# Radix sort inside the dense pass: building the digit one-hots on the scalar engine instead of the vector engine

A Trainium2 kernel in raw Bass, reviewed for correctness before it was run.

## The reference

~~~python
import numpy as np
import jax
import jax.numpy as jnp
def _softmax(x, axis=-1):
    return jax.nn.softmax(x, axis=axis)
def _gelu(x):
    return jax.nn.gelu(x, approximate=True)
def _silu(x):
    return jax.nn.silu(x)
def _sigmoid(x):
    return jax.nn.sigmoid(x)
def _layernorm(x, axis=-1, eps=1e-05):
    m = jnp.mean(x, axis=axis, keepdims=True)
    v = jnp.var(x, axis=axis, keepdims=True)
    return (x - m) / jnp.sqrt(v + eps)
def _scatter_add(tgt, idx, src, axis=0):
    return tgt.at[idx].add(src)
def _segment_sum(src, seg, n):
    return jax.ops.segment_sum(src, seg, n)
kernel_name = 'mk_gnn_resnorm_d4_gnn_r64_904304'
def setup_inputs(seed: int=0):
    np.random.seed(seed)
    _w = jnp.asarray
    def _rec_inputs():
        import jax
        import jax.numpy as jnp
        _gk = jax.random.key(seed)
        x = -0.000202 + 1 * jax.random.normal(jax.random.fold_in(_gk, 1), (100000, 128), jnp.float32)
        src = jax.random.randint(jax.random.fold_in(_gk, 2), (25000,), 0, 100000, jnp.int32)
        dst = jnp.minimum((100000 * jax.random.uniform(jax.random.fold_in(_gk, 3), (25000,)) ** 2.0).astype(jnp.int32), 99999)
        _o = jnp.argsort(dst, stable=True)
        src = src[_o]
        dst = dst[_o]
        edge_attr_128 = -8.16379e-05 + 0.999858 * jax.random.normal(jax.random.fold_in(_gk, 12), (25000, 128), jnp.float32)
        edge_type_8 = jax.random.randint(jax.random.fold_in(_gk, 14), (25000,), 0, 8, jnp.int32)
        edge_weight = jax.random.uniform(jax.random.fold_in(_gk, 15), (25000,), jnp.float32, 0.0, 1)
        return (x, src, dst, edge_attr_128, edge_type_8, edge_weight)
    x, src, dst, edge_attr_128, edge_type_8, edge_weight = _rec_inputs()
    def _L0_gnn_setup():
        import jax, jax.numpy as jnp
        import numpy as np
        N = 50000
        E = 10000
        IN_DIM = 128
        OUT_DIM = 128
        EPS = 1e-05
        key = jax.random.key(seed)
        k1, k2, k3, k4 = jax.random.split(key, 4)
        x = jax.random.normal(k1, (N, IN_DIM), dtype=jnp.float32)
        edge_index = jax.random.randint(k2, (2, E), 0, N, dtype=jnp.int64)
        W = jax.random.normal(k3, (OUT_DIM, IN_DIM), dtype=jnp.float32) * (1.0 / np.sqrt(IN_DIM))
        b = jax.random.normal(k4, (OUT_DIM,), dtype=jnp.float32) * 0.01
        gamma = jnp.ones((OUT_DIM,), dtype=jnp.float32)
        beta = jnp.zeros((OUT_DIM,), dtype=jnp.float32)
        return {'x': x, 'edge_index': edge_index, 'W': W, 'b': b, 'gamma': gamma, 'beta': beta}
    _L0_gnn_all = _L0_gnn_setup()
    _L0_gnn_in = {k: v for k, v in _L0_gnn_all.items() if k in ('W', 'b', 'gamma', 'beta')}
    del _L0_gnn_all
    def _L1_gnn_setup():
        import jax, jax.numpy as jnp
        import numpy as np
        N_NODES = 50000
        N_EDGES = 12500
        FEAT_DIM = 128
        EMB_DIM = 64
        NUM_RELS = 8
        key = jax.random.key(seed)
        k1, k2, k3, k4, k5, k6, k7 = jax.random.split(key, 7)
        inputs = jax.random.normal(k1, (N_NODES, FEAT_DIM), dtype=jnp.float32)
        src = jax.random.randint(k2, (N_EDGES,), 0, N_NODES, dtype=jnp.int32)
        dst = jax.random.randint(k3, (N_EDGES,), 0, N_NODES, dtype=jnp.int32)
        rel = jax.random.randint(k4, (N_EDGES,), 0, NUM_RELS, dtype=jnp.int32)
        rel_emb = jax.random.normal(k5, (NUM_RELS, EMB_DIM), dtype=jnp.float32)
        in_dim = 2 * FEAT_DIM + EMB_DIM
        bound = 1.0 / np.sqrt(in_dim)
        W = jax.random.uniform(k6, (FEAT_DIM, in_dim), minval=-bound, maxval=bound, dtype=jnp.float32)
        b = jax.random.uniform(k7, (FEAT_DIM,), minval=-bound, maxval=bound, dtype=jnp.float32)
        return {'inputs': inputs, 'rel_emb': rel_emb, 'W': W, 'b': b, 'src': src, 'dst': dst, 'rel': rel}
    _L1_gnn_all = _L1_gnn_setup()
    _L1_gnn_in = {k: v for k, v in _L1_gnn_all.items() if k in ('rel_emb', 'W', 'b')}
    del _L1_gnn_all
    def _L2_gnn_setup():
        import jax, jax.numpy as jnp
        import numpy as np
        NEG_SLOPE = 0.2
        key = jax.random.key(seed)
        ks = jax.random.split(key, 8)
        N, E, H = (50000, 12500, 128)
        node_attr = jax.random.normal(ks[0], (N, H), dtype=jnp.float32)
        edge_attr = jax.random.normal(ks[1], (E, H), dtype=jnp.float32)
        edge_index = jax.random.randint(ks[2], (2, E), 0, N, dtype=jnp.int64)
        lim_n = 1.0 / np.sqrt(H)
        W_node = jax.random.uniform(ks[3], (H, H), jnp.float32, -lim_n, lim_n)
        b_node = jax.random.uniform(ks[4], (H,), jnp.float32, -lim_n, lim_n)
        lim_e = 1.0 / np.sqrt(3 * H)
        W_edge = jax.random.uniform(ks[5], (3 * H, 1), jnp.float32, -lim_e, lim_e)
        b_edge = jax.random.uniform(ks[6], (1,), jnp.float32, -lim_e, lim_e)
        return {'node_attr': node_attr, 'edge_attr': edge_attr, 'edge_index': edge_index, 'num_nodes': N, 'W_node': W_node, 'b_node': b_node, 'W_edge': W_edge, 'b_edge': b_edge}
    _L2_gnn_all = _L2_gnn_setup()
    _L2_gnn_in = {k: v for k, v in _L2_gnn_all.items() if k in ('W_node', 'b_node', 'W_edge', 'b_edge')}
    del _L2_gnn_all
    def _L3_gnn_setup():
        import jax, jax.numpy as jnp
        import numpy as np
        N_NODES = 100000
        N_EDGES = 25000
        NFEAT = 128
        NHID = 64
        def _gcn_layer(h, src, dst, edge_weight, w, b, n_nodes):
            support = h @ w
            msgs = support[src] * edge_weight[:, None]
            agg = jax.ops.segment_sum(msgs, dst, num_segments=n_nodes)
            return agg + b
        key = jax.random.key(seed)
        ks = jax.random.split(key, 8)
        x = jax.random.normal(ks[0], (N_NODES, NFEAT), dtype=jnp.float32)
        src = jax.random.randint(ks[1], (N_EDGES,), 0, N_NODES, dtype=jnp.int32)
        dst = jax.random.randint(ks[2], (N_EDGES,), 0, N_NODES, dtype=jnp.int32)
        edge_weight = jax.random.uniform(ks[3], (N_EDGES,), dtype=jnp.float32)
        w1 = jax.random.normal(ks[4], (NFEAT, NHID), dtype=jnp.float32) * (1.0 / np.sqrt(NFEAT))
        b1 = jnp.zeros((NHID,), dtype=jnp.float32)
        w2 = jax.random.normal(ks[5], (NHID, 2 * NHID), dtype=jnp.float32) * (1.0 / np.sqrt(NHID))
        b2 = jnp.zeros((2 * NHID,), dtype=jnp.float32)
        return {'x': x, 'src': src, 'dst': dst, 'edge_weight': edge_weight, 'w1': w1, 'b1': b1, 'w2': w2, 'b2': b2}
    _L3_gnn_all = _L3_gnn_setup()
    _L3_gnn_in = {k: v for k, v in _L3_gnn_all.items() if k in ('w1', 'b1', 'w2', 'b2')}
    del _L3_gnn_all
    return {'x': x, 'src': src, 'dst': dst, 'edge_attr_128': edge_attr_128, 'edge_type_8': edge_type_8, 'edge_weight': edge_weight, 'L0_gnn_W': _L0_gnn_in['W'], 'L0_gnn_b': _L0_gnn_in['b'], 'L0_gnn_gamma': _L0_gnn_in['gamma'], 'L0_gnn_beta': _L0_gnn_in['beta'], 'L1_gnn_rel_emb': _L1_gnn_in['rel_emb'], 'L1_gnn_W': _L1_gnn_in['W'], 'L1_gnn_b': _L1_gnn_in['b'], 'L2_gnn_W_node': _L2_gnn_in['W_node'], 'L2_gnn_b_node': _L2_gnn_in['b_node'], 'L2_gnn_W_edge': _L2_gnn_in['W_edge'], 'L2_gnn_b_edge': _L2_gnn_in['b_edge'], 'L3_gnn_w1': _L3_gnn_in['w1'], 'L3_gnn_b1': _L3_gnn_in['b1'], 'L3_gnn_w2': _L3_gnn_in['w2'], 'L3_gnn_b2': _L3_gnn_in['b2']}
def reference(x, src, dst, edge_attr_128, edge_type_8, edge_weight, L0_gnn_W, L0_gnn_b, L0_gnn_gamma, L0_gnn_beta, L1_gnn_rel_emb, L1_gnn_W, L1_gnn_b, L2_gnn_W_node, L2_gnn_b_node, L2_gnn_W_edge, L2_gnn_b_edge, L3_gnn_w1, L3_gnn_b1, L3_gnn_w2, L3_gnn_b2):
    import jax
    import jax.numpy as jnp
    def _L0_gnn_ref(x, edge_index, W, b, gamma, beta):
        import jax, jax.numpy as jnp
        import numpy as np
        N = 50000
        E = 10000
        IN_DIM = 128
        OUT_DIM = 128
        EPS = 1e-05
        src, dst = (edge_index[0], edge_index[1])
        n = x.shape[0]
        agg = jax.ops.segment_sum(x[src], dst, num_segments=n)
        deg = jax.ops.segment_sum(jnp.ones(src.shape[0], dtype=x.dtype), dst, num_segments=n)
        deg = jnp.maximum(deg + 1.0, 1.0)[:, None]
        out = (x + agg) / deg
        out = out @ W.T + b
        mu = jnp.mean(out, axis=-1, keepdims=True)
        var = jnp.mean((out - mu) ** 2, axis=-1, keepdims=True)
        out = (out - mu) * jax.lax.rsqrt(var + EPS) * gamma + beta
        return jax.nn.relu(out)
    def _L1_gnn_ref(inputs, rel_emb, W, b, src, dst, rel):
        import jax, jax.numpy as jnp
        import numpy as np
        N_NODES = 50000
        N_EDGES = 12500
        FEAT_DIM = 128
        EMB_DIM = 64
        NUM_RELS = 8
        N, F = inputs.shape
        R = rel_emb.shape[0]
        triple = jnp.concatenate([inputs[src], inputs[dst], rel_emb[rel]], axis=-1)
        msg = triple @ W.T + b
        seg = rel.astype(jnp.int32) * N + dst.astype(jnp.int32)
        per_rel = jax.ops.segment_sum(msg, seg, num_segments=R * N)
        out = jnp.tanh(per_rel.reshape(R, N, F)).sum(axis=0)
        return out
    def _L2_gnn_ref(node_attr, edge_attr, edge_index, num_nodes, W_node, b_node, W_edge, b_edge):
        import jax, jax.numpy as jnp
        import numpy as np
        NEG_SLOPE = 0.2
        N, H = node_attr.shape
        src, dst = (edge_index[0], edge_index[1])
        h = node_attr @ W_node + b_node
        We, Ws, Wd = (W_edge[:H], W_edge[H:2 * H], W_edge[2 * H:])
        logits = (edge_attr @ We + h[src] @ Ws + h[dst] @ Wd + b_edge).reshape(-1)
        e = jax.nn.leaky_relu(logits, NEG_SLOPE)
        seg_max = jax.ops.segment_max(e, src, num_segments=N)
        exp_e = jnp.exp(e - seg_max[src])
        seg_sum = jax.ops.segment_sum(exp_e, src, num_segments=N)
        a = exp_e / seg_sum[src]
        agg = jax.ops.segment_sum(a[:, None] * h[dst], src, num_segments=N)
        return jax.nn.leaky_relu(h + agg, NEG_SLOPE)
    def _L3_gnn_ref(x, src, dst, edge_weight, w1, b1, w2, b2):
        import jax, jax.numpy as jnp
        import numpy as np
        N_NODES = 100000
        N_EDGES = 25000
        NFEAT = 128
        NHID = 64
        def _gcn_layer(h, src, dst, edge_weight, w, b, n_nodes):
            support = h @ w
            msgs = support[src] * edge_weight[:, None]
            agg = jax.ops.segment_sum(msgs, dst, num_segments=n_nodes)
            return agg + b
        n = x.shape[0]
        h = jax.nn.sigmoid(_gcn_layer(x, src, dst, edge_weight, w1, b1, n))
        out = jax.nn.sigmoid(_gcn_layer(h, src, dst, edge_weight, w2, b2, n))
        return out
    edge_index = jnp.stack([src, dst])
    x = _layernorm(x + _L0_gnn_ref(x, edge_index, L0_gnn_W, L0_gnn_b, L0_gnn_gamma, L0_gnn_beta), axis=-1)
    x = _layernorm(x + _L1_gnn_ref(x, L1_gnn_rel_emb, L1_gnn_W, L1_gnn_b, src, dst, edge_type_8), axis=-1)
    x = _layernorm(x + _L2_gnn_ref(x, edge_attr_128, edge_index, 100000, L2_gnn_W_node, L2_gnn_b_node, L2_gnn_W_edge, L2_gnn_b_edge), axis=-1)
    x = _layernorm(x + _L3_gnn_ref(x, src, dst, edge_weight, L3_gnn_w1, L3_gnn_b1, L3_gnn_w2, L3_gnn_b2), axis=-1)
    return x
_drawn_inputs = setup_inputs
def setup_inputs(seed=0):
    import zlib
    import numpy as np
    out = dict(_drawn_inputs(seed))
    spreads = {'L0_gnn_gamma': (1.0, 0.2),
     'L0_gnn_beta': (0.0, 0.1),
     'L3_gnn_b1': (0.0, 0.8),
     'L3_gnn_b2': (0.0, 0.339)}
    factors = {'edge_attr_128': 8.0,
     'edge_weight': 3.453,
     'L0_gnn_b': 7.084,
     'L1_gnn_b': 3.587,
     'L2_gnn_W_edge': 7.878,
     'L3_gnn_w1': 8.0}
    for name, (base, spread) in spreads.items():
        noise = np.random.default_rng([zlib.crc32(name.encode()), seed]).standard_normal(out[name].shape)
        drawn = base * np.exp(spread * noise) if base else spread * noise
        out[name] = jnp.asarray(drawn.astype(out[name].dtype))
    for name, factor in factors.items():
        out[name] = (out[name] * factor).astype(out[name].dtype)
    return out
~~~

## The kernel before

This version passed the check below.

Parts that the change does not touch are left out, as marked.

~~~python
import concourse.bass as bass
from concourse import mybir
from contextlib import ExitStack
F32 = mybir.dt.float32
BF16 = mybir.dt.bfloat16
FP16 = mybir.dt.float16
I32 = mybir.dt.int32
ALU = mybir.AluOpType
ACT = mybir.ActivationFunctionType
AX = mybir.AxisListType
P = 125
R = P + 1
K = 8
Q = 4
D = 128
HID = 64
RELS = 8
LOW_BITS = 9
BINS = 1 << LOW_BITS
EPS = 1e-5
SLOPE = 0.2
FAR = 1 << 20
COLS = 8
SRC, DST, REL, WEIGHT, LOGIT = range(5)
class Chain:
    def __init__(self, engine, sem, turn=0, steps=0, before=0, held=None):
        self.engine, self.sem, self.base, self.steps, self.n = engine, sem, turn * steps + before, steps, 0
        self.held = held
# ... lines 29 to 39 left out
class Kernel:
# ... lines 41 to 50 left out
    def sb(self, name, shape, dt=F32):
        return self.ctx.enter_context(self.nc.sbuf_tensor(name, shape, dt))
    def sort_sb(self, name, shape, dt=F32):
        return self.sorting.enter_context(self.nc.sbuf_tensor(name, shape, dt))
    def semaphore(self, name):
# ... lines 56 to 60 left out
        s = free.pop(0) if free else self.nc.alloc_semaphore(name)
        self.in_use.append((kind, s))
        return s
    def queue(self, name, added):
        if name not in self.queues:
            self.queues[name] = Queue(self.nc.alloc_semaphore(name))
# ... lines 67 to 78 left out
    def dram(self, name, shape, dt=F32):
        return self.nc.dram_tensor(name, shape, dt, kind="Internal").ap()
# ... lines 81 to 86 left out
def prepare(k):
# ... lines 88 to 113 left out
    with ExitStack() as own:
        def sb(name, shape, dt=F32):
            return own.enter_context(nc.sbuf_tensor(name, shape, dt))
        def sem(name):
            return k.semaphore((name))
# ... lines 119 to 141 left out
        ps = own.enter_context(nc.psum_tensor("ps", [D, 8, 512], F32))
# ... lines 143 to 151 left out
        LOADS = 20
# ... lines 153 to 257 left out
def edge_table(k):
# ... lines 259 to 264 left out
    with ExitStack() as own:
        def sb(name, shape, dt=F32):
            return own.enter_context(nc.sbuf_tensor(name, shape, dt))
        def sem(name):
            return k.semaphore((name))
# ... lines 270 to 281 left out
        count = own.enter_context(nc.psum_tensor("count", [1, 4, 512], F32))
# ... lines 283 to 292 left out
        with nc.Block() as block:
            @block.sync
            def _(sp):
# ... lines 296 to 301 left out
                with sp.Fori(0, k.turns) as i:
                    sp.wait_ge(attr_used, i * K)
                    sp.dma_start(attr[:, :, :], attr_rows[:, bass.ds(i * K, K), :]).then_inc(attr_loaded, 16)
                sp.wait_ge(guards, 32)
            @block.gpsimd
# ... lines 307 to 318 left out
            def _(pe):
                pe.wait_ge(steps, 1)
                with pe.Fori(0, k.tiles // 2) as i:
                    for t in range(2):
                        for m in range(4):
                            pe.wait_ge(onehots, i * 8 + t * 4 + m + 1)
                            nc.tensor.matmul(count[:, m, :], ones_col[:, :], onehot[:, t * 4 + m, :], start=False,
                                             stop=True, skip_group_check=True).then_inc(counted, 1)
            @block.vector
            def _(dve):
# ... lines 329 to 343 left out
                with dve.Fori(0, k.turns) as i:
# ... lines 345 to 353 left out
                    for t in range(K):
                        for m in range(4):
# ... lines 356 to 359 left out
                            v.tensor_scalar(onehot[:, (t % 2) * 4 + m, :], k.bins[:, :],
                                            dig[:, m, bass.ds(i * K + t, 1)], None,
                                            ALU.is_equal).then_inc(onehots, 1)
                dve.wait_ge(counted, k.tiles * 4)
                c.done(v.tensor_copy(seen[:, :, :], count[:, :, :]))
# ... lines 365 to 371 left out
class Norms:
# ... lines 373 to 376 left out
    def moments(self, c, b, s):
# ... lines 378 to 384 left out
        return ins
    def root(self, act, which=""):
        def step(i, b):
            self.flow.wait(act, "mv" + which, i, b)
            self.k.nc.scalar.activation(self.std[b][:, :], self.mv[b][:, :, 1], ACT.Sqrt,
                                        bias=self.k.eps1[0:self.rows, :]).then_inc(self.flow.on["std" + which], 1)
        return step
    def shift(self, dve, which=""):
# ... lines 393 to 423 left out
class Flow:
# ... lines 425 to 431 left out
    def sb(self, what, shape, dt=F32):
        return self.own.enter_context(self.k.nc.sbuf_tensor(f"{self.name}_{what}", shape, dt))
# ... lines 434 to 437 left out
    def ps(self, what, shape, copies=1):
        some = [self.own.enter_context(self.k.nc.psum_tensor(f"{self.name}_{what}{n}", shape, F32))
                for n in range(copies)]
        return [some[b % copies] for b in range(self.slots)]
    def sem(self, what):
        return self.k.semaphore(f"{self.name}_{what}")
    def sems(self, *names):
        for n in names:
            self.on[n] = self.sem(n)
    def norms(self, rows, tiles):
        return Norms(self, rows, tiles)
    def item(self, i, b):
        return i * self.slots + b
    def wait(self, engine, event, i, b, back=0, per=1, part=1):
        if isinstance(event, str):
            event = self.on[event]
        value = (self.item(i, b) - back) * per + part
        if isinstance(value, int):
            value = min(value, self.items * per)
        if not isinstance(value, int) or value > 0:
            engine.wait_ge(event, value)
    def arrived(self, engine, sem, i, amount=16, before=0):
        value = (i + (1 - before)) * amount
        if isinstance(sem, Queue):
            sem, value = sem.sem, value + sem.before
        if not isinstance(value, int) or value > 0:
            engine.wait_ge(sem, value)
# ... lines 465 to 472 left out
    def hold(self, engine):
        engine.sem_inc(self.holder(engine), 1)
    def run(self, engine, steps, parts=1, begin=None, before=None, beside=None):
        lag = self.stages // self.slots
        def turn(i, part=0, first=False, last=False):
            ahead = before(part) if before and not last else {}
            after = beside(part) if beside and not last else {}
            for tau in range(self.stages):
                slot, stage = divmod(tau, lag)
# ... lines 482 to 485 left out
                    if stage < 0:
                        stage, back = stage + self.stages, 1
                    if stage in steps and not (back and first) and not (not back and last):
                        steps[stage](i - back, b)
                slot, stage = divmod(tau, lag)
                if stage in after:
                    after[stage](i, slot)
        for part in range(parts):
            start, end = part * self.turns // parts, (part + 1) * self.turns // parts
            if begin:
                begin(part)
            if part == 0:
                turn(0, first=True)
                turn(1)
                start = 2
            with engine.Fori(start, end) as i:
                turn(i, part)
        turn(self.turns, last=True)
class Radix:
    def __init__(self, k, fl, own):
        self.k, self.fl = k, fl
        nc = k.nc
        def sb(what, shape, dt=F32):
            return own.enter_context(nc.sbuf_tensor(f"radix_{what}", shape, dt))
        assert fl.turns % 4 == 0 and fl.slots % 2 == 0 and k.tiles * 4 == fl.items * Q
        self.part_turns = fl.turns // 4
        self.onehot = sb("onehot", [P, 2 * Q, BINS], BF16)
        self.picked = sb("picked", [P, 2, BINS])
        self.place = fl.each("place", [P, Q])
        self.place_i = fl.each("place_i", [P, Q], I32)
        self.payload = fl.each("payload", [P, Q, COLS])
        self.rows = sb("rows", [P, k.tiles, COLS])
        self.high = sb("high", [P, 2, k.tiles], I32)
        self.highf = sb("highf", [P, k.tiles])
        self.rank = own.enter_context(nc.psum_tensor("radix_rank", [P, 2, 512], F32))
        self.scattered = [k.queue(f"scattered_0_{b}", fl.turns * Q * 16) for b in range(fl.slots)]
        self.rows_loaded, self.digit_steps = fl.sem("rows_loaded"), fl.sem("digit_steps")
        fl.sems("onehots", "ranked", "read", "based", "placed")
        self.tables = (k.by_src1, k.by_src, k.by_dst1, k.by_dst)
    def tile(self, part, i, b):
        return (i - part * self.part_turns) * (self.fl.slots * Q) + b * Q
    def load_rows(self, sp, part):
        if part % 2:
            for b in range(self.fl.slots):
                self.fl.arrived(sp, self.scattered[b], part * self.part_turns - 1, Q * 16)
            sp.dma_start(self.rows[:, :, :], self.tables[part - 1][1:self.k.E + 1, :].rearrange("(t p) w -> p t w", p=P)
                         ).then_inc(self.rows_loaded, 16)
    def first_rows(self, pe, part):
        if part:
            pe.wait_ge(self.fl.on["read"], part * self.k.tiles)
        pe.wait_ge(self.fl.on["based"], part + 1)
        for bank in range(2):
            self.k.nc.tensor.matmul(self.rank[:, bank, :], self.k.ones_row[:, 0:P], self.k.base[:, part, :],
                                    start=True, stop=True, skip_group_check=True)
    def count(self, pe, h):
        def add(bank, mask, slot):
            return self.k.nc.tensor.matmul(self.rank[:, bank, :], self.k.below[:, mask, :], self.onehot[:, slot, :],
                                           start=False, stop=True, skip_group_check=True)
        def step(i, b):
            fl = self.fl
            for t in (2 * h, 2 * h + 1):
                at = (b % 2) * Q + t
                fl.wait(pe, "read", i, b, per=Q, part=t - 1)
                add(t % 2, 1, (at - 2) % (2 * Q))
                add(t % 2, 2, (at - 1) % (2 * Q))
                fl.wait(pe, "onehots", i, b, per=Q, part=t + 1)
                add(t % 2, 0, at).then_inc(fl.on["ranked"], 1)
        return step
    def digits(self, dve, part):
        v, k, fl = self.k.nc.vector, self.k, self.fl
        if part:
            dve.wait_ge(fl.on["ranked"], part * k.tiles)
        v.memset(self.onehot[:, 2 * Q - 2:, :], 0.0).then_inc(fl.on["based"], 1)
        if part % 2:
            c = Chain(dve, self.digit_steps, part // 2, 3)
            dve.wait_ge(self.rows_loaded, 16 * (part // 2 + 1))
            c.done(v.tensor_copy(self.high[:, 0, :], self.rows[:, :, SRC if part == 1 else DST]))
            c.done(v.tensor_scalar(self.high[:, 1, :], self.high[:, 0, :], LOW_BITS, None, ALU.logical_shift_right))
            c.done(v.tensor_copy(self.highf[:, :], self.high[:, 1, :]))
            c.close()
    def mark(self, dve, part):
        digits = self.highf[:, :] if part % 2 else self.k.digits[:, part // 2, :]
        def step(i, b):
            for t in range(Q):
                self.fl.wait(dve, "ranked", i, b, per=Q, part=t - 5)
                self.k.nc.vector.tensor_scalar(self.onehot[:, (b % 2) * Q + t, :], self.k.bins[:, :],
                                               digits[:, bass.ds(self.tile(part, i, b) + t, 1)], None,
                                               ALU.is_equal).then_inc(self.fl.on["onehots"], 1)
        return step
    def pick(self, dve, part, h):
        v, fl = self.k.nc.vector, self.fl
        rows = self.rows if part % 2 else self.k.edges
        def step(i, b):
            c = fl.chain(dve, f"v_pick{h}", i, b, 2 + h)
            for t in (2 * h, 2 * h + 1):
                fl.wait(dve, "ranked", i, b, per=Q, part=t + 1)
                c.done(v.tensor_tensor_reduce(out=self.picked[:, t % 2, :], in0=self.rank[:, t % 2, :],
                                              in1=self.onehot[:, (b % 2) * Q + t, :], scale=1.0, scalar=0.0,
                                              op0=ALU.mult, op1=ALU.add, accum_out=self.place[b][:, t:t + 1]))
                dve.sem_inc(fl.on["read"], 1)
            if h:
                fl.arrived(dve, self.scattered[b], i, Q * 16, before=1)
                v.tensor_copy(self.payload[b][:, :, :], rows[:, bass.ds(self.tile(part, i, b), Q), :])
                c.done(v.tensor_copy(self.place_i[b][:, :], self.place[b][:, :]))
                dve.sem_inc(fl.on["placed"], 1)
            c.close()
        return step
    def scatter(self, pool, part):
        def step(i, b):
            self.fl.wait(pool, "placed", i, b)
            self.fl.hold(pool)
            for t in range(Q):
                self.k.nc.gpsimd.indirect_dma_start(
                    self.tables[part], bass.IndirectOffsetOnAxis(ap=self.place_i[b][:, t:t + 1], axis=0),
                    self.payload[b][:, t, :], None).then_inc(self.scattered[b].sem, 16)
        return step
# ... lines 602 to 604 left out
def dense(k):
# ... lines 606 to 619 left out
    h1_stored = fl.sem("h1_stored")
    fl.sems("t", "c", "o", "square", "std0", "o_read", "summed", "mv", "std", "nm", "x1", "x2", "t2", "c2", "o2", "relu", "summed3",
            "mv3", "std3", "nm3", "x3", "s4", "mv4", "std4", "nm4", "x4")
    radix = Radix(k, fl, fl.own)
    def rows(table, i, b):
        group = table[bass.ds((i * 5 + b // 2) * (P * K), P * K), :].rearrange("(p j) d -> p j d", p=P)
        return group[:, (b % 2) * Q:(b % 2) * Q + Q, :]
    with nc.Block() as block:
        @block.gpsimd
        def _(pool):
            def norm2(i, b):
                fl.wait(pool, "nm", i, b)
                fl.arrived(pool, x23_stored[b], i, 32, before=1)
                fl.hold(pool)
                for j in range(Q):
# ... lines 635 to 637 left out
            def norm3(i, b):
# ... lines 639 to 645 left out
                nc.gpsimd.tensor_tensor(s4[b][:, :, :], x3[b], k.sig2B[0:P, :].unsqueeze(1).to_broadcast([P, Q, D]),
                                        ALU.add).then_inc(fl.on["s4"], 1)
            fl.run(pool, {10: norm2, 18: norm3}, 4, beside=lambda part: {2: radix.scatter(pool, part)})
            radix.landed(pool)
        @block.sync
        def _(sp):
            def load(i, b):
                fl.arrived(sp, out_stored[b], i, 32, before=1)
                fl.hold(sp)
                halves(sp, x[b], rows(k.arg["x"], i, b), x_loaded[b])
            def store_h1(i, b):
                if b % 2 == 0:
                    sp.dma_start(k.h1[bass.ds((i * 5 + b // 2) * (P * K), P * K), :].rearrange("(p j) d -> p (j d)", p=P),
                                 k.sig1B[:, :]).then_inc(h1_stored, 16)
            def store_x1(i, b):
# ... lines 661 to 671 left out
            fl.run(sp, {0: load, 1: store_h1, 11: store_x1, 19: store_x23, 26: store_out}, 4,
                   begin=lambda part: radix.load_rows(sp, part))
            for b in range(fl.slots):
                for stored in (x1_stored, x23_stored, out_stored):
# ... lines 676 to 678 left out
        def _(pe):
# ... lines 680 to 699 left out
            fl.run(pe, {3: transpose, 5: layer0, 11: transpose2, 13: layer2}, 4,
                   begin=lambda part: radix.first_rows(pe, part),
                   beside=lambda part: {0: radix.count(pe, 0), 1: radix.count(pe, 1)})
        @block.scalar
        def _(act):
# ... lines 705 to 709 left out
            def variance0(i, b):
                fl.wait(act, "o", i, b)
                fl.wait(act, "summed", i, b, back=fl.slots)
                for j in range(Q):
                    a.activation(junk[b][:, :], O[b][:, j // 2, j % 2, 0:D], ACT.Square,
                                 accum_out=ss[b][:, j:j + 1]).then_inc(fl.on["square"], 1)
                    fl.wait(act, "square", i, b, per=Q, part=j + 1)
                a.activation(std0[b][:, :], ss[b][:, :], ACT.Sqrt, bias=k.eps1[0:P, :],
                             scale=1.0 / D).then_inc(fl.on["std0"], 1)
            def root1(i, b):
                fl.wait(act, "mv", i, b)
                a.activation(norm.std[b][:, :], norm.mv[b][:, :, 1], ACT.Sqrt, bias=k.eps1[0:P, :])
                a.activation(std2[b][:, :], norm.mv[b][:, :, 1], ACT.Sqrt, bias=k.eps2[0:P, :],
                             scale=1.0 + EPS).then_inc(fl.on["std"], 1)
            def norm1(i, b):
                fl.wait(act, "nm", i, b)
                fl.arrived(act, x1_stored[b], i, 32, before=1)
                normalise(k, x1[b], s[b], norm.rs[b], norm.nm[b]).then_inc(fl.on["x1"], 1)
            def copy2(i, b):
                fl.wait(act, "t2", i, b)
                fl.wait(act, "o2", i, b, back=2)
                a.activation(x2T[b][:, :, 0:P], T2[b][:, :, 0:P], ACT.Copy).then_inc(fl.on["c2"], 1)
            def relu(i, b):
                fl.wait(act, "o2", i, b)
                a.activation(pairs(s4[b]), O2[b][:, :, :, 0:D], ACT.Relu).then_inc(fl.on["relu"], 1)
            def norm4(i, b):
                fl.wait(act, "nm4", i, b)
                fl.arrived(act, out_stored[b], i, 32, before=1)
                normalise(k, x4[b], s4[b], norm.rs[b], norm.nm[b]).then_inc(fl.on["x4"], 1)
            fl.run(act, {4: copy, 6: variance0, 8: root1, 10: norm1, 12: copy2, 14: relu, 16: norm.root(act, "3"),
                         21: norm.root(act, "4"), 24: norm4}, 4)
        @block.vector
        def _(dve):
            v = nc.vector
            def sum1(i, b):
                c = fl.chain(dve, "v_sum1", i, b, 4)
                fl.wait(dve, "std0", i, b)
                fl.wait(dve, "x2", i, b, back=fl.slots)
                c.done(v.reciprocal(rs0[b][:, :], std0[b][:, :]))
                for j in range(Q):
                    ins = v.scalar_tensor_tensor(s[b][:, j, :], O[b][:, j // 2, j % 2, D:], rs0[b][:, j:j + 1],
                                                 k.betaB[0:P, :], ALU.mult, ALU.add)
                c.done(ins)
                dve.sem_inc(fl.on["o_read"], 1)
                c.done(v.scalar_tensor_tensor(s[b][:, :, :], s[b][:, :, :], 0.0, x[b][:, :, :], ALU.max, ALU.add))
                dve.sem_inc(fl.on["summed"], 1)
                norm.moments(c, b, s[b]).then_inc(fl.on["mv"], 1)
                c.close()
            def shift1(i, b):
                c = fl.chain(dve, "v_shift1", i, b, 1)
                fl.wait(dve, "std", i, b)
                v.reciprocal(norm.rs[b][:, :], norm.std[b][:, :])
                c.done(v.reciprocal(rs2[b][:, :], std2[b][:, :]))
                for nm, rs in ((norm.nm, norm.rs), (nm2, rs2)):
                    ins = v.scalar_tensor_tensor(nm[b][:, :], norm.mv[b][:, :, 0], -1.0, rs[b][:, :], ALU.mult, ALU.mult)
                ins.then_inc(fl.on["nm"], 1)
            def sum3(i, b):
                c = fl.chain(dve, "v_sum3", i, b, 2)
                fl.wait(dve, "relu", i, b)
                c.done(v.tensor_tensor(pairs(s3[b]), O2[b][:, :, :, D:], pairs(s4[b]), ALU.add))
                dve.sem_inc(fl.on["summed3"], 1)
                norm.moments(c, b, s3[b]).then_inc(fl.on["mv3"], 1)
                c.close()
            def sum4(i, b):
                c = fl.chain(dve, "v_sum4", i, b, 1)
                fl.wait(dve, "s4", i, b)
                norm.moments(c, b, s4[b]).then_inc(fl.on["mv4"], 1)
                c.close()
            fl.run(dve, {7: sum1, 9: shift1, 15: sum3, 17: norm.shift(dve, "3"), 20: sum4, 23: norm.shift(dve, "4")}, 4,
                   begin=lambda part: radix.digits(dve, part),
                   before=lambda part: {0: radix.mark(dve, part), 1: radix.pick(dve, part, 0),
                                        2: radix.pick(dve, part, 1)})
    fl.own.close()
class Order:
    def __init__(self, k, name, table, key):
        nc = k.nc
        self.k, self.key = k, key
        own = self.own = ExitStack()
        def sb(what, shape, dt=F32):
            return own.enter_context(nc.sbuf_tensor(f"{name}_{what}", shape, dt))
        def sem(what):
            return k.semaphore((f"{name}_{what}"))
        self.cols = sb("cols", [R, k.tiles, COLS])
        self.keys = sb("keys_in", [R, k.tiles])
        self.ids = sb("ids", [R, 6, k.tiles], I32)
        self.lead = sb("lead", [R, 2, k.tiles], I32)
        self.keys_out = k.dram(f"{name}_keys", (1, k.tiles * R))
        with ExitStack() as tmp:
            raw = tmp.enter_context(nc.sbuf_tensor(f"{name}_raw", [R, k.tiles, COLS], F32))
            before = tmp.enter_context(nc.sbuf_tensor(f"{name}_before", [R, k.tiles, 1], F32))
            same = tmp.enter_context(nc.sbuf_tensor(f"{name}_same", [R, k.tiles], F32))
            loaded, keys_stored, steps = (sem(x) for x in ("loaded", "keys_stored", "steps"))
            with nc.Block() as block:
                @block.sync
                def _(sp):
                    slow = dict(allow_slow_non_contiguous=True)
                    sp.dma_start(raw[1:R, :, :], table[1:k.E + 1, :].rearrange("(t p) w -> p t w", p=P)).then_inc(loaded, 16)
                    sp.dma_start(raw[0:1, 0:k.tiles - 1, :],
                                 table[1 + P:k.E + 1, :].rearrange("(t p) w -> p t w", p=P)[0:1]).then_inc(loaded, 16)
                    sp.dma_start(before[1:R, :, :], table[0:k.E, key:key + 1].rearrange("(t p) w -> p t w", p=P),
                                 **slow).then_inc(loaded, 16)
                    sp.wait_ge(loaded, 48)
# ... lines 812 to 814 left out
                    sp.wait_ge(keys_stored, 32)
                @block.vector
                def _(dve):
                    v = nc.vector
                    c = Chain(dve, steps)
                    v.memset(raw[0:1, k.tiles - 1:, :], 0.0)
                    c.done(v.memset(before[0:1, :, :], 0.0))
                    dve.wait_ge(loaded, 48)
                    c.done(v.tensor_copy(self.cols[:, :, :], raw[:, ::-1, :]))
# ... lines 824 to 828 left out
                    v.tensor_scalar(self.ids[:, 4:6, :], ends, 2.0, 1.0, ALU.mult, ALU.add)
                    c.done(v.tensor_tensor(same[:, :], self.cols[:, :, key], before[:, ::-1, 0], ALU.is_equal))
                    c.done(v.memset(same[0:1, :], 1.0))
                    c.done(v.scalar_tensor_tensor(same[:, :], same[:, :], float(FAR), self.cols[:, :, key],
# ... lines 833 to 835 left out
class Edges(Flow):
    def __init__(self, k, name, order, stages):
# ... lines 838 to 841 left out
        self.gather_list, self.scatter_list = (), ()
    def tile(self, i, b):
        return (i * self.slots + b) * 2
    def gathers(self, ids, freed, *of):
# ... lines 846 to 855 left out
    def scattered_before(self, engine, n, i, b):
        self.arrived(engine, self.scattered[n][b], i, 32, before=1)
    def gather(self, pool, i, b):
        g = self.k.nc.gpsimd
# ... lines 860 to 863 left out
        c.done(g.tensor_copy(self.ix[b][:, :, :], self.order.ids[:, self.gather_ids, bass.ds(self.tile(i, b), 2)]))
# ... lines 865 to 870 left out
    def scatter(self, pool, n, i, b):
# ... lines 872 to 876 left out
        c.done(g.tensor_copy(self.lx[n][b][:, :], self.order.lead[:, lead, bass.ds(self.tile(i, b), 2)]))
# ... lines 878 to 896 left out
    def load_keys(self, sp, i, b):
        self.wait(sp, "masks", i, b, back=self.slots)
        self.hold(sp)
        keys = self.order.keys_out[:, bass.ds((self.k.tiles - 2) * R - self.tile(i, b) * R, 2 * R)]
# ... lines 901 to 903 left out
    def masks(self, dve, i, b):
        self.arrived(dve, self.keys_loaded[b], i, 32)
        self.wait(dve, "total", i, b, back=2, per=2, part=2)
        for j in range(2):
            n = self.tile(i, b) + j
# ... lines 909 to 912 left out
    def totals(self, pe, i, b, out, rows):
        self.wait(pe, "masks", i, b)
        for j in range(2):
            self.wait(pe, "carried", i, b, per=2, part=j)
            self.k.nc.tensor.matmul(out(j), self.sel[b][:, j, :], rows(j), start=True,
                                    stop=True).then_inc(self.on["total"], 1)
    def carry(self, act, i, b, buffers, tot, filled):
        width = self.spare_row.shape[1]
        for j in range(2):
            self.wait(act, "total", i, b, per=2, part=j + 1)
            if j == 0:
                to = buffers[b][0:1, 1, 0:width]
# ... lines 925 to 932 left out
    def carried(self, engine, i, b):
        self.wait(engine, "carried", i, b, per=2, part=2)
def layer0(k, order):
    nc = k.nc
    fl = Edges(k, "l0", order, 30)
    W = D + 1
# ... lines 939 to 948 left out
    with nc.Block() as block:
# ... lines 950 to 972 left out
        def _(act):
# ... lines 974 to 980 left out
            def variance0(i, b):
                fl.wait(act, "o", i, b)
                fl.wait(act, "summed", i, b, back=fl.slots)
                for j in range(2):
                    a.activation(junk[b][:, :], O[b][:, j, 0:D], ACT.Square,
                                 accum_out=ss[b][:, j:j + 1]).then_inc(fl.on["square"], 1)
                    fl.wait(act, "square", i, b, per=2, part=j + 1)
                a.activation(std0[b][:, :], ss[b][:, :], ACT.Sqrt, bias=k.eps1[0:R, :],
                             scale=1.0 / D).then_inc(fl.on["std0"], 1)
            def norm1(i, b):
                fl.wait(act, "nm", i, b)
# ... lines 992 to 1025 left out
def layer1(k, order):
    nc = k.nc
    fl = Edges(k, "l1", order, 40)
    XS, XD = fl.each("xs", [R, 2, D]), fl.each("xd", [R, 2, D])
# ... lines 1030 to 1038 left out
    T, TR = fl.ps("T", [D, 4, D]), fl.ps("TR", [RELS, 4, D])
# ... lines 1040 to 1046 left out
    with nc.Block() as block:
# ... lines 1048 to 1057 left out
        def _(pe):
# ... lines 1059 to 1067 left out
            def message(i, b):
                fl.wait(pe, "c", i, b)
                fl.wait(pe, "wide", i, b, back=1, per=2, part=2)
                for j in range(2):
                    t.matmul(Y[b][:, j, :], xT[b][:, j, :], k.W1aT[:, :], start=True, stop=False)
# ... lines 1073 to 1075 left out
            def total(j):
                def step(i, b):
                    fl.wait(pe, "masks", i, b)
                    fl.wait(pe, "wide", i, b, per=2, part=j + 1)
                    fl.wait(pe, "carried", i, b, per=2, part=j)
                    fl.wait(pe, "bent", i, b, back=1, per=2, part=j + 1)
                    for h in range(2):
                        ins = t.matmul(tot[:, j, h, :], fl.sel[b][:, j, :], wide[:, j, 512 * h:512 * h + 512],
# ... lines 1084 to 1097 left out
        def _(act):
            a = nc.scalar
            def carry_in(i, b):
                fl.wait(act, "wide", i, b, per=2, part=1)
                fl.wait(act, "total", i, b, per=2, part=0)
                if not (isinstance(i, int) and fl.item(i, b) == 0):
                    a.activation(wide[0:1, 0, :].rearrange("p (h d) -> p h d", h=2), tot[0:1, 1, :, :],
                                 ACT.Copy).then_inc(fl.on["carried"], 1)
            def carry_over(i, b):
                fl.wait(act, "wide", i, b, per=2, part=2)
                fl.wait(act, "total", i, b, per=2, part=1)
                a.activation(wide[0:1, 1, :].rearrange("p (h d) -> p h d", h=2), tot[0:1, 0, :, :],
                             ACT.Copy).then_inc(fl.on["carried"], 1)
            def bend(j):
                def step(i, b):
                    fl.wait(act, "total", i, b, per=2, part=j + 1)
                    fl.wait(act, "reduced", i, b, back=1, per=2, part=j + 1)
                    if j == 0:
                        carry_over(i, b)
# ... lines 1117 to 1127 left out
            def relu(i, b):
                fl.wait(act, "o2", i, b)
                a.activation(s3[b][:, :, :], O2[b][:, :, 0:D], ACT.Relu).then_inc(fl.on["relu"], 1)
            def norm3(i, b):
                fl.wait(act, "nm3", i, b)
# ... lines 1133 to 1136 left out
        def _(dve):
# ... lines 1138 to 1144 left out
            def relations(i, b):
                fl.wait(dve, "wide", i, b, back=fl.slots, per=2, part=2)
                v.tensor_tensor(rels[b][:, :, :],
                                order.cols[:, bass.ds(fl.tile(i, b), 2), REL:REL + 1].to_broadcast([R, 2, RELS]),
                                iota8[:, :].unsqueeze(1).to_broadcast([R, 2, RELS]),
                                ALU.is_equal).then_inc(fl.on["rels"], 1)
            def widen(j):
                def step(i, b):
# ... lines 1153 to 1155 left out
                    fl.wait(dve, "rels", i, b)
                    fl.wait(dve, "total", i, b, back=1, per=2, part=j + 1)
                    v.tensor_tensor(wide[:, j, :].rearrange("p (r d) -> p r d", r=RELS),
                                    Y[b][:, j, :].unsqueeze(1).to_broadcast([R, RELS, D]),
# ... lines 1160 to 1162 left out
            def reduce(j):
                def step(i, b):
                    fl.wait(dve, "bent", i, b, per=2, part=j + 1)
                    fl.wait(dve, "x2", i, b, back=fl.slots)
                    v.tensor_reduce(s[b][:, j, :], bent[:, j, :].rearrange("p (r d) -> p d r", r=RELS),
                                    AX.X, ALU.add).then_inc(fl.on["reduced"], 1)
                return step
            def sum2(i, b):
                c = fl.chain(dve, "v_sum2", i, b, 2)
                fl.wait(dve, "reduced", i, b, per=2, part=2)
                c.done(v.tensor_tensor(s[b][:, :, :], s[b][:, :, :], XD[b][:, :, :], ALU.add))
                dve.sem_inc(fl.on["summed"], 1)
# ... lines 1175 to 1186 left out
def logits(k, order, rows_s, rows_d, scores):
    nc = k.nc
    fl = Edges(k, "l2a", order, 10)
    XS, XD = fl.each("xs", [R, 2, D]), fl.each("xd", [R, 2, D])
# ... lines 1191 to 1195 left out
    with nc.Block() as block:
# ... lines 1197 to 1216 left out
        def _(dve):
            v = nc.vector
            def dots(i, b):
# ... lines 1220 to 1229 left out
                c.done(v.scalar_tensor_tensor(e[b][:, 1, :], e[b][:, 0, :], k.logit0[:, :],
                                              order.cols[:, bass.ds(fl.tile(i, b), 2), LOGIT], ALU.add, ALU.add))
                v.scalar_tensor_tensor(scores[:, bass.ds(fl.tile(i, b), 2)], e[b][:, 1, :], SLOPE,
# ... lines 1233 to 1236 left out
def segment_softmax(k, table, key, scores, probs):
    nc = k.nc
    L = k.tiles
    LOW = -1e30
    s_d, p_d = k.dram("scores_edges", (1, k.E)), k.dram("probs_edges", (1, k.E))
    ends_d, carry_d = k.dram("row_ends", (P, 6)), k.dram("row_carries", (2, P))
    with ExitStack() as own:
        def sb(what, shape, dt=F32):
            return own.enter_context(nc.sbuf_tensor(f"smax_{what}", shape, dt))
        def sem(what):
            return k.semaphore((f"smax_{what}"))
# ... lines 1248 to 1337 left out
def layer2(k, order, rows_s, rows_d, probs):
    nc = k.nc
    fl = Edges(k, "l2b", order, 30)
    W = D + 1
    XS, XD, z, x3, x4 = (fl.each(n, [R, 2, D]) for n in ("xs", "xd", "z", "x3", "x4"))
    s = s4 = z
    V = fl.each("v", [R, 2, D + 4])
# ... lines 1345 to 1352 left out
    with nc.Block() as block:
# ... lines 1354 to 1382 left out
        def _(act):
            a = nc.scalar
            def weigh(i, b):
                fl.arrived(act, rows_loaded[b], i, 64)
                fl.wait(act, "total", i, b, back=fl.slots, per=2, part=2)
                for j in range(2):
                    prob = probs[:, bass.ds(fl.tile(i, b) + j, 1)]
                    a.activation(V[b][:, j, 0:D], XD[b][:, j, :], ACT.Copy, scale=prob)
                a.activation(V[b][:, :, D], probs[:, bass.ds(fl.tile(i, b), 2)], ACT.Copy).then_inc(fl.on["weighted"], 1)
            def carry(i, b):
                fl.carry(act, i, b, V, tot, lambda ni, nb: fl.wait(act, "weighted", ni, nb))
            def copy(i, b):
                fl.wait(act, "t", i, b)
                fl.wait(act, "o", i, b, back=2)
                a.activation(zT[b][:, :, :], T[b][:, 0:2, 0:R], ACT.Copy).then_inc(fl.on["c"], 1)
            def relu(i, b):
                fl.wait(act, "o", i, b)
                fl.wait(act, "x3", i, b, back=fl.slots)
                a.activation(s[b][:, :, :], O[b][:, :, 0:D], ACT.Relu).then_inc(fl.on["relu"], 1)
            def norm3(i, b):
                fl.wait(act, "nm", i, b)
                fl.scattered_before(act, 0, i, b)
                normalise(k, x3[b], s[b], norm.rs[b], norm.nm[b]).then_inc(fl.on["x3"], 1)
            def norm4(i, b):
                fl.wait(act, "nm4", i, b)
                fl.scattered_before(act, 1, i, b)
# ... lines 1409 to 1442 left out
def layer3(k, order, last):
# ... lines 1444 to 1446 left out
    XS, V, A = (fl.each(n, [R, 2, W]) for n in ("xs", "v", "a"))
    XD, s, x4 = (fl.each(n, [R, 2, D]) for n in ("xd", "s", "x4"))
    y = fl.each("y", [R, 2, to_width])
    AT = fl.each("aT", [W, 2, R], copies=2)
# ... lines 1451 to 1461 left out
    with nc.Block() as block:
# ... lines 1463 to 1494 left out
        def _(act):
            a = nc.scalar
            def weigh(i, b):
                fl.gathered_all(act, i, b)
                fl.wait(act, "total", i, b, back=fl.slots, per=2, part=2)
                for j in range(2):
                    ins = a.activation(V[b][:, j, :], XS[b][:, j, :], ACT.Copy,
                                       scale=order.cols[:, bass.ds(fl.tile(i, b) + j, 1), WEIGHT])
                ins.then_inc(fl.on["weighted"], 1)
            def carry(i, b):
                fl.carry(act, i, b, V, tot, lambda ni, nb: fl.wait(act, "weighted", ni, nb))
            def copy(i, b):
                fl.wait(act, "t", i, b)
                fl.wait(act, "o", i, b, back=2)
                a.activation(AT[b][:, :, :], T[b][:, 0:2, 0:R], ACT.Copy).then_inc(fl.on["c"], 1)
            def bend(i, b):
# ... lines 1511 to 1515 left out
                a.activation(y[b][:, :, :], O[b][:, 0:2, 0:to_width], ACT.Sigmoid).then_inc(fl.on["y"], 1)
            def norm4(i, b):
                fl.wait(act, "nm", i, b)
                fl.scattered_before(act, 0, i, b)
# ... lines 1520 to 1589 left out
_INS = ["x", "src", "dst", "edge_attr_128", "edge_type_8", "edge_weight",
# ... lines 1591 to 1594 left out
def kernel(**inputs):
# ... lines 1596 to 1601 left out
    for name in _INS:
        a = _np.ascontiguousarray(inputs[name])
        arrays[f"in_{name}"] = a
        args[name] = nc.dram_tensor(f"in_{name}", a.shape, _mybir.dt.from_np(a.dtype), kind="ExternalInput").ap()
    n_nodes, features = inputs["x"].shape
    args["out"] = nc.dram_tensor("out", (n_nodes, features), _mybir.dt.float32, kind="ExternalOutput").ap()
# ... lines 1608 to 1611 left out
~~~

## The change

The dense pass runs a four-part radix sort beside its matrix work, and the vector engine built each tile's one-hot row with an `is_equal`. This version moves that work to the scalar engine. `Square` gives the squared distance between the digit and each bin for four tiles, and one `Relu` of one minus that distance turns all four into exact one-hots. Two new semaphores, `digits` and `apart`, hand over the digits of each part and order the two activation steps.

~~~diff
--- before.py
+++ after.py
@@ -509,8 +509,10 @@
             return own.enter_context(nc.sbuf_tensor(f"radix_{what}", shape, dt))
         assert fl.turns % 4 == 0 and fl.slots % 2 == 0 and k.tiles * 4 == fl.items * Q
         self.part_turns = fl.turns // 4
         self.onehot = sb("onehot", [P, 2 * Q, BINS], BF16)
+        self.apart = sb("apart", [P, Q, BINS], BF16)
+        self.one = sb("one", [P, 1])
         self.picked = sb("picked", [P, 2, BINS])
         self.place = fl.each("place", [P, Q])
         self.place_i = fl.each("place_i", [P, Q], I32)
         self.payload = fl.each("payload", [P, Q, COLS])
@@ -519,9 +521,9 @@
         self.highf = sb("highf", [P, k.tiles])
         self.rank = own.enter_context(nc.psum_tensor("radix_rank", [P, 2, 512], F32))
         self.scattered = [k.queue(f"scattered_0_{b}", fl.turns * Q * 16) for b in range(fl.slots)]
         self.rows_loaded, self.digit_steps = fl.sem("rows_loaded"), fl.sem("digit_steps")
-        fl.sems("onehots", "ranked", "read", "based", "placed")
+        fl.sems("onehots", "ranked", "read", "based", "placed", "digits", "apart")
         self.tables = (k.by_src1, k.by_src, k.by_dst1, k.by_dst)
     def tile(self, part, i, b):
         return (i - part * self.part_turns) * (self.fl.slots * Q) + b * Q
     def load_rows(self, sp, part):
@@ -554,24 +556,33 @@
     def digits(self, dve, part):
         v, k, fl = self.k.nc.vector, self.k, self.fl
         if part:
             dve.wait_ge(fl.on["ranked"], part * k.tiles)
+        else:
+            v.memset(self.one[:, :], 1.0)
         v.memset(self.onehot[:, 2 * Q - 2:, :], 0.0).then_inc(fl.on["based"], 1)
         if part % 2:
             c = Chain(dve, self.digit_steps, part // 2, 3)
             dve.wait_ge(self.rows_loaded, 16 * (part // 2 + 1))
             c.done(v.tensor_copy(self.high[:, 0, :], self.rows[:, :, SRC if part == 1 else DST]))
             c.done(v.tensor_scalar(self.high[:, 1, :], self.high[:, 0, :], LOW_BITS, None, ALU.logical_shift_right))
             c.done(v.tensor_copy(self.highf[:, :], self.high[:, 1, :]))
             c.close()
-    def mark(self, dve, part):
+        dve.sem_inc(fl.on["digits"], 1)
+    def mark(self, act, part):
+        a, fl = self.k.nc.scalar, self.fl
         digits = self.highf[:, :] if part % 2 else self.k.digits[:, part // 2, :]
         def step(i, b):
+            fl.wait(act, "onehots", i, b, per=Q, part=0)
             for t in range(Q):
-                self.fl.wait(dve, "ranked", i, b, per=Q, part=t - 5)
-                self.k.nc.vector.tensor_scalar(self.onehot[:, (b % 2) * Q + t, :], self.k.bins[:, :],
-                                               digits[:, bass.ds(self.tile(part, i, b) + t, 1)], None,
-                                               ALU.is_equal).then_inc(self.fl.on["onehots"], 1)
+                ins = a.activation(self.apart[:, t, :], self.k.bins[:, :], ACT.Square, scale=-1.0,
+                                   bias=digits[:, bass.ds(self.tile(part, i, b) + t, 1)])
+            ins.then_inc(fl.on["apart"], 1)
+            fl.wait(act, "apart", i, b)
+            fl.wait(act, "ranked", i, b, back=1, per=Q, part=2)
+            at = (b % 2) * Q
+            a.activation(self.onehot[:, at:at + Q, :], self.apart[:, :, :], ACT.Relu, scale=-1.0,
+                         bias=self.one[:, :]).then_inc(fl.on["onehots"], Q)
         return step
     def pick(self, dve, part, h):
         v, fl = self.k.nc.vector, self.fl
         rows = self.rows if part % 2 else self.k.edges
@@ -736,9 +747,11 @@
                 fl.wait(act, "nm4", i, b)
                 fl.arrived(act, out_stored[b], i, 32, before=1)
                 normalise(k, x4[b], s4[b], norm.rs[b], norm.nm[b]).then_inc(fl.on["x4"], 1)
             fl.run(act, {4: copy, 6: variance0, 8: root1, 10: norm1, 12: copy2, 14: relu, 16: norm.root(act, "3"),
-                         21: norm.root(act, "4"), 24: norm4}, 4)
+                         21: norm.root(act, "4"), 24: norm4}, 4,
+                   begin=lambda part: act.wait_ge(fl.on["digits"], part + 1),
+                   before=lambda part: {0: radix.mark(act, part)})
         @block.vector
         def _(dve):
             v = nc.vector
             def sum1(i, b):
@@ -776,10 +789,10 @@
                 norm.moments(c, b, s4[b]).then_inc(fl.on["mv4"], 1)
                 c.close()
             fl.run(dve, {7: sum1, 9: shift1, 15: sum3, 17: norm.shift(dve, "3"), 20: sum4, 23: norm.shift(dve, "4")}, 4,
                    begin=lambda part: radix.digits(dve, part),
-                   before=lambda part: {0: radix.mark(dve, part), 1: radix.pick(dve, part, 0),
-                                        2: radix.pick(dve, part, 1)})
+                   before=lambda part: {1: radix.pick(dve, part, 0),
+                                         2: radix.pick(dve, part, 1)})
     fl.own.close()
 class Order:
     def __init__(self, k, name, table, key):
         nc = k.nc
~~~

## The check

The check is the build for the chip, then a run in the instruction-level simulator with its race detector on. The run must end, and the outputs must be finite and agree with the reference within bounds. The ways it can end:

A. it passes
B. a data race: two accesses to the same memory (SBUF, PSUM or DRAM) that nothing orders, a PSUM bank conflict among them
C. a semaphore race: a wait that different increments can meet, or an increment or clear that is not ordered with a wait and can change what the wait sees
D. deadlock or hang: instructions wait on each other for ever, whether the build finds the cycle, the simulator stops, or the run times out
E. NaN or inf turns up in an output or on the way
F. wrong values: finite, but they differ from the reference by more than the check allows
G. a read of memory that was never written or still holds another tile's data, or an access out of bounds
H. the build refuses the kernel: no space, an operand or instruction that the hardware rules do not allow, or a check of the builder such as low-precision accumulation
I. the chip stops the program with an error

## The review, before the run

Sizes: 20 turns of 10 slots give 200 items of Q = 4 tiles. Each part has 5 turns, 50 items and 200 tiles. Let n be the item and g = 4n + t the tile.

**Numerics.** `Square` with `scale=-1.0` and the digit as bias gives (digit − bin)². In BF16, 0 and 1 are exact and larger squares stay well above 1. `Relu(1 − apart)` is therefore exactly 1 or 0. Safe.

**`apart`.** Item n's squares wait for `onehots` ≥ 4n, so the previous `Relu` has finished reading. The `Relu` waits for `apart` ≥ n + 1, which the fourth square raises. Safe.

**`onehot`, scalar write against PE reads.** Slot g mod 8 last held tile g − 8, which counts g − 8 to g − 6 read. The single wait `back=1, per=Q, part=2` asks for `ranked` ≥ 4n − 2. That equals the old bound g − 5 at t = 3. Safe.

**`onehot`, scalar write against DVE picks.** These used to share an engine. Item n overwrites item n − 2, so `read` must have reached 4n − 4. `ranked` ≥ 4n − 2 includes the count of tile 4n − 3, which PE issued after waiting for `read` ≥ 4n − 4. Each `read` increment follows a `c.done`. Ordered through PE.

**`onehot`, scalar write before pick.** PE waits for `onehots`, and the pick waits for `ranked`. The `Relu` adds Q at once, so totals stay 4 per item and 800 overall, provided the builder takes a compute increment of 4.

**Memset of slots 6 and 7.** Item 50p + 1 is the first in the part to write them. It waits for `ranked` ≥ 200p + 2, and PE's first counts of the part follow `based` ≥ p + 1. Safe, although in parts 0 and 2 `digits` itself does not show that the memset has finished.

**`highf`.** In parts 1 and 3 the `digits` increment follows the chain. The rewrite in part 3 waits for `ranked` ≥ 600, after every read in part 1. Safe.

**Deadlock.** `mark(n)` runs at tau 3n and needs PE's first count step at 3n − 3. That step needs a pick at 3n − 4. At a part boundary DVE waits, apart from its own chain, on work of earlier turns and, in parts 1 and 3, on `rows_loaded`, whose load waits only on scatters of earlier turns. No cycle found.

**Space.** `apart` costs 4 KiB per partition. The full allocation is not visible, so a small risk remains.

**`self.one`: the least trusted place.** DVE writes it in part 0 with `v.memset(self.one[:, :], 1.0)`, which carries no increment. The next memset raises `based`, and then `dve.sem_inc(fl.on["digits"], 1)` runs. In part 0 there is no `Chain` and no wait on either memset between them.

Every other visible `sem_inc` that publishes a DVE result follows a `c.done`, for example `c.done(ins)` before `dve.sem_inc(fl.on["o_read"], 1)`. The Trainium skill's page "PSUM — Partial Sum Buffer" says that a sequencer-only increment fires once earlier instructions are dispatched, not completed. `digits` reaching 1 therefore does not show that `one` has been written.

The scalar engine reads `one` as `bias=self.one[:, :]`. For item 0 the waits are:
- `digits` ≥ 1, which does not cover the memset.
- `onehots` ≥ 0, which is not emitted.
- `apart` ≥ 1, the engine's own work.
- `ranked` ≥ −2, which is not emitted.

The scalar engine never waits for `based`. From item 1 on, `ranked` ≥ 2 leads through PE to `based`, and in-order completion covers the earlier memset. The first `Relu` alone has no such path.

In time the tiny memset will almost surely finish during the four squares, so values should be right and no NaN is expected. A detector that goes by ordering should still report the DVE write against the scalar read. It would pass only if the simulator treats `sem_inc` as waiting for the engine's earlier work. A completion wait on the `one` memset before `sem_inc` would close it.

Chances: A 0.23, B 0.61, C 0.03, D 0.03, E 0.01, F 0.02, G 0.01, H 0.06, I 0.00.

Forecast: B.

## The result

The version failed with a data race.

~~~text
RaceCondition: Single-core race (core 0)
READ(radix_one) without proper synchronization with prior op WRITE(radix_one) which is DVE instruction #1316, but this READ is only synchronized with DVE instructions through #1315.
Prior Instruction I-13070 : DVE Memset out=[dt.float32@radix_one_set:[[1, 125], [1, 1]]] mode=Const constant=1065353216 
Current Instruction I-8646 : ACT Activation out=[dt.bfloat16@radix_onehot_set:[[4096, 125], [1, 2048]]] in=[dt.bfloat16@radix_apart_set:[[2048, 125], [1, 2048]], dt.float32@radix_one_set:[[1, 125], [1, 1]], -1, 0] func=ActivationFunctionType.Relu  update:S[dense_onehots]+=4
~~~

## The repair

A later version passed the same check. Against the failing version:

~~~diff
--- before.py
+++ after.py
@@ -552,28 +552,29 @@
                 add(t % 2, 2, (at - 1) % (2 * Q))
                 fl.wait(pe, "onehots", i, b, per=Q, part=t + 1)
                 add(t % 2, 0, at).then_inc(fl.on["ranked"], 1)
         return step
     def digits(self, dve, part):
         v, k, fl = self.k.nc.vector, self.k, self.fl
         if part:
             dve.wait_ge(fl.on["ranked"], part * k.tiles)
         else:
-            v.memset(self.one[:, :], 1.0)
+            v.memset(self.one[:, :], 1.0).then_inc(fl.on["digits"], 1)
         v.memset(self.onehot[:, 2 * Q - 2:, :], 0.0).then_inc(fl.on["based"], 1)
         if part % 2:
             c = Chain(dve, self.digit_steps, part // 2, 3)
             dve.wait_ge(self.rows_loaded, 16 * (part // 2 + 1))
             c.done(v.tensor_copy(self.high[:, 0, :], self.rows[:, :, SRC if part == 1 else DST]))
             c.done(v.tensor_scalar(self.high[:, 1, :], self.high[:, 0, :], LOW_BITS, None, ALU.logical_shift_right))
             c.done(v.tensor_copy(self.highf[:, :], self.high[:, 1, :]))
             c.close()
-        dve.sem_inc(fl.on["digits"], 1)
+        if part:
+            dve.sem_inc(fl.on["digits"], 1)
     def mark(self, act, part):
         a, fl = self.k.nc.scalar, self.fl
         digits = self.highf[:, :] if part % 2 else self.k.digits[:, part // 2, :]
         def step(i, b):
             fl.wait(act, "onehots", i, b, per=Q, part=0)
             for t in range(Q):
                 ins = a.activation(self.apart[:, t, :], self.k.bins[:, :], ACT.Square, scale=-1.0,
                                    bias=digits[:, bass.ds(self.tile(part, i, b) + t, 1)])
             ins.then_inc(fl.on["apart"], 1)
~~~

## Which parts matter

Each of these was run through the same check:

- only the part of the repair at lines 561 to 561 (from `v.memset(self.one[:, :], 1.0)`) of the failing version: failed with a semaphore race ("SemaphoreRace: Activation (I-8641) waits for semaphore $184 dense_digits >= 1, which can be met by DVE (I-13070) (incremented it to 1) and also by DVE (I-13072) (incremented it to 2): on hardware the wait may pass after either.")
- only the part of the repair at lines 570 to 570 (from `dve.sem_inc(fl.on["digits"], 1)`) of the failing version: deadlocked ("DeadlockException: Deadlock detected! / simulate(): machine quiescent with 46 timeline(s) still parked — deadlock: /   core 0 I-13073: parked on SemWait { wait: SyncWait { sync_type: semaphore, id: 180, ant_name: Some("dense_ranked"), wait_mode: sem_ge_imm, wait_value: Some(1), wait_reg: None }, receive_overhead_ns: 7 }")

## Why

**The fault.** In part 0, `digits` issues two vector-engine memsets and then publishes. `v.memset(self.one[:, :], 1.0)` carries no increment. The next memset raises `based`. Then `dve.sem_inc(fl.on["digits"], 1)` runs as an instruction of its own, with no `Chain` step between it and either memset.

The scalar engine's only direct hand-over from that code is `act.wait_ge(fl.on["digits"], part + 1)`. The increment that meets it is not the completion of any memset, so it says nothing about `one`.

The reader is the `Relu` with `bias=self.one[:, :]`. For item n its wait on `ranked` is (n − 1)·4 + 2 = 4n − 2. For n = 0 that is −2, and `Flow.wait` emits nothing. The wait on `onehots` is 0 and is not emitted either. `apart` ≥ 1 is the scalar engine's own work.

From n = 1 the wait is `ranked` ≥ 2. It reaches the memsets through PE, whose `first_rows` waits for `based`. So only item 0's `Relu` lacks a path.

The tool says the same in its own count. The memset is DVE instruction #1316, and the read is "only synchronized with DVE instructions through #1315". The message does not name the item; item 0 follows from the arithmetic.

**The repair.** The changed memset line, with `.then_inc(fl.on["digits"], 1)`, puts the increment on the instruction that produces `one`. The wait for `digits` ≥ 1 then means that `one` is written. The guard `if part:` removes the part 0 `sem_inc`, so `digits` still gains exactly one per part and totals 1 to 4 against waits of 1 to 4. This is a cure: a real ordering replaces a missing one. In parts 1 and 3 the kept `sem_inc` still follows the chain's steps.

**Each half alone.** With only the memset line, part 0 raises `digits` twice. The wait for 1 can be met by I-13070, the memset, or by I-13072, which takes it to 2. The tool calls that a semaphore race. By count, part 1's wait for 2 would then be met before `highf` is written; the run stopped earlier and does not show this.

With only the guard, nothing raises `digits` in part 0. On the scalar engine, `act.wait_ge(fl.on["digits"], part + 1)` comes before the first `mark`. The next increment on the vector engine stands in part 1's `digits`, after all of part 0's picks.

The first pick, item 0 at t = 0, needs `ranked` ≥ 1, and no other visible wait has that value. It matches the parked wait. PE's first raise of `ranked` stands behind its wait for `onehots` ≥ 1. The first raise of `onehots` stands behind the scalar engine's wait. So the vector engine waits for PE, PE for the scalar engine, and the scalar engine for an increment that the vector engine reaches only later.

Both lines are therefore needed, and only together did they pass. The squares, the `apart` waits, the merged `ranked` wait and the increment by `Q` were left as they were.

**Not settled.** The runs do not show whether the values of the failing version were right. They also do not show what synchronised the scalar engine through #1315. Waiting for the `one` memset's completion before the `sem_inc` should work too; not run.

## On a chip

The hazard is real in principle: the Trainium skill's page "PSUM — Partial Sum Buffer" says that a sequencer-only increment can fire while earlier engine instructions are still in flight, so item 0's `Relu` could read `one` before it holds 1.0 and build wrong one-hots. By the code, that read comes only after four 512-element squares while the memset writes one element per partition, so harm looks unlikely; no run on a chip is shown.

## The review in hindsight

The review named the cause and chose the right letter. The deciding step was to ask what the increment of `digits` proves: "In part 0 there is no `Chain` and no wait on either memset between them." It then listed the waits before item 0's `Relu` with their values and found that `ranked` ≥ −2 is not emitted. That isolated the one read without a path, and the tool reported that pair of instructions.

The other suspicions it closed by count, such as `ranked` ≥ 4n − 2 against PE's reads and the picks, agree with the repair, which left those waits alone and passed. Its suggested fix, a completion wait before `sem_inc`, differs from the one used and was not run. Its deadlock check uses a lag of three stages per slot, and the stage count of this flow is in lines left out.

## What to carry to other kernels

When work moves to another engine, list each new constant or buffer the reader takes and find what orders the read after its writer's completion; a separate `sem_inc` after a write that was neither waited for nor drained does not prove that the write landed. Check the first trip on its own, because waits whose value is zero or negative vanish there and may be the only path that protects later trips. When an increment is moved onto the producer, remove the old one on that path in the same edit, and check what else the old one published: here adding alone gave a semaphore race and removing alone gave a deadlock.
